# Prologue reordering: first group's transposed activations split by channel chunk, with query projection and weight staging moved earlier

A Trainium2 kernel in raw Bass, reviewed for correctness before it was run.

## The reference

~~~python
import numpy as np
import jax
import jax.numpy as jnp
def _softmax(x, axis=-1):
    return jax.nn.softmax(x, axis=axis)
def _gelu(x):
    return jax.nn.gelu(x, approximate=True)
def _silu(x):
    return jax.nn.silu(x)
def _sigmoid(x):
    return jax.nn.sigmoid(x)
def _layernorm(x, axis=-1, eps=1e-05):
    m = jnp.mean(x, axis=axis, keepdims=True)
    v = jnp.var(x, axis=axis, keepdims=True)
    return (x - m) / jnp.sqrt(v + eps)
def _scatter_add(tgt, idx, src, axis=0):
    return tgt.at[idx].add(src)
def _segment_sum(src, seg, n):
    return jax.ops.segment_sum(src, seg, n)
kernel_name = 'mk_adaln_d1_jaxref_r2_58bae6'
def setup_inputs(seed: int=0):
    np.random.seed(seed)
    _w = jnp.asarray
    def _L0_attn_setup():
        import jax, jax.numpy as jnp
        import numpy as np
        B, T, D, H = (4, 512, 512, 16)
        key = jax.random.key(seed)
        ks = jax.random.split(key, 7)
        x = jax.random.normal(ks[0], (B, T, D), dtype=jnp.float32)
        scale = 0.02
        Wq = jax.random.normal(ks[1], (D, D), dtype=jnp.float32) * scale
        Wk = jax.random.normal(ks[2], (D, D), dtype=jnp.float32) * scale
        Wv = jax.random.normal(ks[3], (D, D), dtype=jnp.float32) * scale
        bq = jax.random.normal(ks[4], (D,), dtype=jnp.float32) * scale
        bk = jax.random.normal(ks[5], (D,), dtype=jnp.float32) * scale
        bv = jax.random.normal(ks[6], (D,), dtype=jnp.float32) * scale
        temperature = jnp.ones((H, 1, 1), dtype=jnp.float32)
        return {'x': x, 'Wq': Wq, 'bq': bq, 'Wk': Wk, 'bk': bk, 'Wv': Wv, 'bv': bv, 'temperature': temperature}
    _L0_attn_in = _L0_attn_setup()
    def _L0_ffn_setup():
        import jax, jax.numpy as jnp
        import numpy as np
        CAPACITY_FACTOR = 0.5
        key = jax.random.key(seed)
        ks = jax.random.split(key, 5)
        B, S, D, F = (4, 2048, 512, 2048)
        scale_in = 1.0 / np.sqrt(D)
        scale_ff = 1.0 / np.sqrt(F)
        return {'hidden_states': jax.random.normal(ks[0], (B, S, D), dtype=jnp.float32), 'w_router': jax.random.normal(ks[1], (D,), dtype=jnp.float32) * scale_in, 'W1': jax.random.normal(ks[2], (D, F), dtype=jnp.float32) * scale_in, 'b1': jnp.zeros((F,), dtype=jnp.float32), 'W2': jax.random.normal(ks[3], (F, D), dtype=jnp.float32) * scale_ff, 'b2': jnp.zeros((D,), dtype=jnp.float32)}
    _L0_ffn_in = _L0_ffn_setup()
    _L0_c = _w((lambda *s: np.random.randn(*s).astype(np.float32) * 0.05)(8, 512))
    _L0_wmod = _w((lambda *s: np.random.randn(*s).astype(np.float32) * 0.05)(512, 6 * 512) * 512 ** (-0.5))
    _d = {'L0_attn_x': _L0_attn_in['x'], 'L0_attn_Wq': _L0_attn_in['Wq'], 'L0_attn_bq': _L0_attn_in['bq'], 'L0_attn_Wk': _L0_attn_in['Wk'], 'L0_attn_bk': _L0_attn_in['bk'], 'L0_attn_Wv': _L0_attn_in['Wv'], 'L0_attn_bv': _L0_attn_in['bv'], 'L0_attn_temperature': _L0_attn_in['temperature'], 'L0_ffn_w_router': _L0_ffn_in['w_router'], 'L0_ffn_W1': _L0_ffn_in['W1'], 'L0_ffn_b1': _L0_ffn_in['b1'], 'L0_ffn_W2': _L0_ffn_in['W2'], 'L0_ffn_b2': _L0_ffn_in['b2'], 'L0_c': _L0_c, 'L0_wmod': _L0_wmod}
    _x0 = _d['L0_attn_x']
    _d['L0_attn_x'] = jax.random.normal(jax.random.fold_in(jax.random.key(seed), 1), (8, 1024, 512), dtype=_x0.dtype)
    del _x0
    return _d
def reference(L0_attn_x, L0_attn_Wq, L0_attn_bq, L0_attn_Wk, L0_attn_bk, L0_attn_Wv, L0_attn_bv, L0_attn_temperature, L0_ffn_w_router, L0_ffn_W1, L0_ffn_b1, L0_ffn_W2, L0_ffn_b2, L0_c, L0_wmod):
    def _L0_attn_ref(x, Wq, bq, Wk, bk, Wv, bv, temperature):
        import jax, jax.numpy as jnp
        import numpy as np
        B, T, D, H = (4, 512, 512, 16)
        b, t, d = x.shape
        h = temperature.shape[0]
        dh = d // h
        q = (x @ Wq + bq).reshape(b, h, dh, t)
        k = (x @ Wk + bk).reshape(b, h, dh, t)
        v = (x @ Wv + bv).reshape(b, h, dh, t)
        attn = jnp.einsum('bhdt,bhds->bhts', k, v) * temperature
        attn = jax.nn.softmax(attn, axis=-1)
        out = jnp.einsum('bhdt,bhts->bhds', q, attn)
        return out.reshape(b, t, d)
    def _L0_ffn_ref(hidden_states, w_router, W1, b1, W2, b2):
        import jax, jax.numpy as jnp
        import numpy as np
        CAPACITY_FACTOR = 0.5
        B, S, D = hidden_states.shape
        k = int(S * CAPACITY_FACTOR)
        scores = jnp.einsum('bsd,d->bs', hidden_states, w_router)
        top_scores, top_idx = jax.lax.top_k(scores, k)
        weights = jax.nn.sigmoid(top_scores)
        selected = jnp.take_along_axis(hidden_states, top_idx[:, :, None], axis=1)
        h = jax.nn.gelu(jnp.einsum('bkd,df->bkf', selected, W1) + b1)
        processed = jnp.einsum('bkf,fd->bkd', h, W2) + b2
        update = weights[:, :, None] * processed
        def scatter_one(xb, ib, ub):
            return xb.at[ib].add(ub)
        output = jax.vmap(scatter_one)(hidden_states, top_idx, update)
        return output
    x = L0_attn_x
    mod = (_silu(L0_c) @ L0_wmod).reshape(L0_c.shape[0], 6, 1, -1)
    sa, ca, ga, sb, cb, gb = (mod[:, 0], mod[:, 1], mod[:, 2], mod[:, 3], mod[:, 4], mod[:, 5])
    ga = (2 * (ga >= 0) - 1) * jnp.maximum(jnp.abs(ga), 0.25)
    gb = (2 * (gb >= 0) - 1) * jnp.maximum(jnp.abs(gb), 0.25)
    h = _layernorm(x, axis=-1) * (1 + ca) + sa
    x = x + ga * _L0_attn_ref(h, L0_attn_Wq, L0_attn_bq, L0_attn_Wk, L0_attn_bk, L0_attn_Wv, L0_attn_bv, L0_attn_temperature)
    h = _layernorm(x, axis=-1) * (1 + cb) + sb
    x = x + gb * _L0_ffn_ref(h, L0_ffn_w_router, L0_ffn_W1, L0_ffn_b1, L0_ffn_W2, L0_ffn_b2)
    return x
_drawn_inputs = setup_inputs
def setup_inputs(seed=0):
    import zlib
    import numpy as np
    out = dict(_drawn_inputs(seed))
    spreads = {'L0_attn_temperature': (1.0, 0.6), 'L0_ffn_b1': (0.0, 0.8), 'L0_ffn_b2': (0.0, 0.711)}
    factors = {'L0_attn_Wq': 6.634,
     'L0_attn_bq': 8.0,
     'L0_attn_Wk': 7.442,
     'L0_attn_bk': 8.0,
     'L0_attn_Wv': 7.631,
     'L0_attn_bv': 8.0}
    for name, (base, spread) in spreads.items():
        noise = np.random.default_rng([zlib.crc32(name.encode()), seed]).standard_normal(out[name].shape)
        drawn = base * np.exp(spread * noise) if base else spread * noise
        out[name] = jnp.asarray(drawn.astype(out[name].dtype))
    for name, factor in factors.items():
        out[name] = (out[name] * factor).astype(out[name].dtype)
    return out
~~~

## The kernel before

This version passed the check below.

Parts that the change does not touch are left out, as marked.

~~~python
from contextlib import ExitStack
import concourse.bass as bass
from concourse import mybir
P = 128
B, T, D = 8, 1024, 512
H = 16
DH = D // H
F = 2048
KEEP = T // 2
CC = D // P
FC = F // P
HG = P // DH
TG = HG * DH * 2
SUBS = 2
PAIRS = SUBS * (T // P)
GB = T // TG
NG = B * GB
NQ = T // P
WS = 64.0
EPS = 1e-5
SLOTS = 3
PROBS = 8
BIG = 1.0e6
GATE_MIN = 0.25
TB = T // P
KT = KEEP // P
ALU = mybir.AluOpType
ACT = mybir.ActivationFunctionType
AX = mybir.AxisListType
# ... lines 30 to 33 left out
AHEAD = 2 * SUBS
class Ranks:
    def __init__(self, nc, ctx):
        def sb(name, shape, dt=F32):
            return ctx.enter_context(nc.sbuf_tensor(name, shape, dt))
        def sem(name):
            return ctx.enter_context(nc.semaphore(name))
# ... lines 41 to 63 left out
COUNTS = 3 * TB - 1
RANK_STEPS = 4
# ... lines 66 to 97 left out
def block_phases(nc, x, w_qkv, b_qkv, temperature, w_router, w_ffn, c, w_mod, out, h_rows, mod_rows, sel_rows, score_rows, r):
# ... lines 99 to 107 left out
    with ExitStack() as ctx:
        def sb(name, shape, dt):
            return ctx.enter_context(nc.sbuf_tensor(name, shape, dt))
        def pb(name, shape):
            return ctx.enter_context(nc.psum_tensor(name, shape, F32))
        def sem(name):
            return ctx.enter_context(nc.semaphore(name))
        W_LEN, H_LEN, S_LEN, KV_LEN = 2 * CC * D, 2 * CC * 2 * P, 2 * HG * 2 * D, 4 * D
# ... lines 116 to 212 left out
        ff2_pe = sem("ff2_pe")
        acc_out = sem("acc_out")
        s_gbb2 = sem("s_gbb2")
        y_gates = sem("y_gates")
        y_base = sem("y_base")
        y_done = sem("y_done")
        s_out = [sem(f"s_out{i}") for i in range(2)]
        s_c = sem("s_c")
        s_bk = sem("s_bk")
        s_in = sem("s_in")
        s_w = [sem(f"s_w{i}") for i in range(3)]
        s_wa = [sem(f"s_wa{i}") for i in range(CC)]
        s_wb = [sem(f"s_wb{i}") for i in range(CC)]
        s_x = [sem(f"s_x{i}") for i in range(4)]
        s_ga = sem("s_ga")
        s_rows = sem("s_rows")
        s_modst = sem("s_modst")
        s_stk = [[[sem(f"s_stk{k}{i}{s}") for s in range(SUBS)] for i in range(2)] for k in range(2)]
        s_st = [sem(f"s_st{i}") for i in range(2)]
# ... lines 232 to 291 left out
        LATE_MODS = ((2, 0), (5, 3), (4, 1), (3, 2))
        UNITS = 2 * PAIRS
        RING = UNITS + 1
        T_AT = 20
        LAG = 4
# ... lines 297 to 308 left out
        ALL_PAIRS = NG * PAIRS + LAG
        ALL_FREED = SLOTS + NG * RING
        LAST = B - 1
        KEPT_AT = (6, 9, 12, 14)
        ORDER = range(B)
        KEPT_FROM = (FC - CC, FC - CC - 1)
# ... lines 315 to 324 left out
        def _(sp):
            for i in range(2):
                sp.sem_inc(s_st[i], 16)
            def load_x(i, n):
                for h2 in range(2):
                    for t in range(2):
                        at = DH * (2 * h2 + t)
                        sp.dma_start(xt[i][at:at + DH], x_g[n, h2, t]).then_inc(s_x[i], 16)
            def stage_w(k, w):
                sp.dma_start(w_stage[k], w.rearrange("(c p) n -> p c n", p=P)).then_inc(s_w[k], 16)
            load_x(0, 0)
            for cc in range(CC):
                sp.dma_start(wa_stage[:, cc], w_mod[cc * P:(cc + 1) * P, 0:2 * D]).then_inc(s_wa[cc], 16)
            sp.dma_start(bk_stage, bk.partition_broadcast(P)).then_inc(s_bk, 16)
            sp.dma_start(temp_all[:], temperature.rearrange("h a b -> (h a b)").partition_broadcast(P)).then_inc(s_bk, 16)
            stage_w(0, Wk)
            load_x(1, 1)
            stage_w(1, Wv)
            sp.dma_start(v_bias[:], bv.partition_broadcast(P)).then_inc(s_in, 16)
            with nc.allow_non_contiguous_dma(reason="512 biases, once"):
                sp.dma_start(bq_col[:], bq.rearrange("(c p) -> p c", p=P)).then_inc(s_in, 16)
            stage_w(2, Wq)
            for cc in range(CC):
                sp.dma_start(wb_stage[cc], w_mod[cc * P:(cc + 1) * P, 2 * D:6 * D]).then_inc(s_wb[cc], 16)
            load_x(2, 2)
            sp.dma_start(router_row[:], w_router.partition_broadcast(P)).then_inc(s_in, 16)
            def replicate(m_par, k, split_count, heads=range(HG)):
                src, parts = ((k16, (0, 0, 1, 1)), (v16, (0, 1, 0, 1)))[k]
                sp.wait_ge(kv_split, split_count)
                for hq in heads:
                    for blk in range(P // DH):
                        sp.dma_start(stacks[m_par][DH * blk:DH * (blk + 1), k, hq, :],
                                     src[DH * hq:DH * (hq + 1), parts[blk], :]).then_inc(s_stk[k][m_par][hq // 2], 16)
            def store_rows(n, par):
                for h2 in range(2):
# ... lines 360 to 379 left out
            def load_scores(bat):
                sp.dma_start(r.srow[:], score_rows[bat].partition_broadcast(P)).then_inc(r.s_srow, 16)
            def load_kept(n):
                with nc.allow_non_contiguous_dma(reason="number and weight of 512 tokens"):
                    sp.wait_ge(r.s_sel, 16 * TB * (n + 1))
                    sp.dma_start(kept[:, n % 2], sel_b[n]).then_inc(s_kept[n % 2], 16)
            def load_weights(j):
# ... lines 387 to 391 left out
                if j >= 2:
                    sp.wait_ge(w_lo, j - 1)
                sp.dma_start(stage[:, j % 2], src).then_inc(s_stage[j], 16)
            def body(b, last):
                ahead = [number(b * GB + g + 3 if g + 3 < GB else ((b + 1) % B) * GB + (g + 3) % GB) for g in range(GB)]
                before = [number(b * GB + g - 1 if g >= 1 else ((b + B - 1) % B) * GB + GB - 1) for g in range(GB)]
                batch_before = number((b + B - 1) % B)
                for g in range(GB):
                    if g == 0:
                        sp.wait_ge(acc_free, b * (GB * SUBS) + 2)
                        sp.dma_start(rows[:, 0, :], mod_rows[b, 0].partition_broadcast(P)).then_inc(s_ga, 16)
                    if last and g == 0:
                        sp.wait_ge(s_sc, 16 * (B - 1))
# ... lines 405 to 423 left out
                    if g == 0:
                        for j in range(1, 4):
                            sp.dma_start(rows[:, j, :], mod_rows[b, j].partition_broadcast(P)).then_inc(s_rows, 16)
                    if g == 1:
                        store_scores(batch_before)
# ... lines 429 to 432 left out
            sp.wait_ge(pv_done, ALL_PAIRS)
            sp.dma_start(b2_row, b2.partition_broadcast(P)).then_inc(s_b, 16)
            sp.dma_start(gb_row[:, 0], mod_rows[0, 3].partition_broadcast(P)).then_inc(s_gb[0], 16)
            for j in range(4, 7):
                load_weights(j)
            for n in ORDER:
# ... lines 439 to 449 left out
                if n + 1 < B:
                    if n >= 1:
                        sp.wait_ge(s_gbb2, n)
                    sp.dma_start(gb_row[:, (n + 1) % 2], mod_rows[n + 1, 3].partition_broadcast(P)).then_inc(s_gb[(n + 1) % 2], 16)
            for i in range(2):
                sp.wait_ge(s_st[i], 128 * (NG // 2 + i) + 16)
# ... lines 456 to 459 left out
        def _(pe):
            def scores_of(b, g, p, h2):
                v = ring_at(p, h2)
                hq, i = 2 * (p // NQ) + h2, p % NQ
                pe.wait_ge(slot_free, freed(b, g, v))
                for half in range(2):
                    mm = nc.tensor.matmul(slot(g, v)[:, half * D:(half + 1) * D],
                                          stacks[g % 2][:, 0, hq, i * P:(i + 1) * P],
                                          stacks[g % 2][:, 1, hq, half * D:(half + 1) * D], start=True, stop=True)
                mm.then_inc(score_pe, 1)
            def kv_slice(par, kk, dst=pj[:]):
                w, p = (wk16, wv16)[kk // 2], kk % 2
                terms = [(cc, a, z) for cc in range(CC) for a, z in ((0, 0), (1, 0), (0, 1))]
                for t, (cc, a, z) in enumerate(terms):
                    mm = nc.tensor.matmul(dst, hT16[par][:, a, cc, p * P:(p + 1) * P], w[:, z, cc, :],
                                          start=(t == 0), stop=(t == len(terms) - 1))
                    if t in (3, 7):
                        yield
                mm.then_inc(kv_pe, 1)
            def q_slice(par, s, dst=pj[:]):
                for ci in range(2):
                    co = 2 * s + ci
                    terms = [(cc, a, z) for cc in range(CC) for a, z in ((0, 0), (1, 0), (0, 1))]
                    for t, (cc, a, z) in enumerate(terms):
# ... lines 484 to 488 left out
                mm.then_inc(q_pe, 1)
            def transposes(dst):
                for cc in range(CC):
                    for s in range(SUBS):
                        mm = nc.tensor.transpose(dst[:, (cc * SUBS + s) * P:(cc * SUBS + s + 1) * P],
                                                 xhat[:, s, cc * P:(cc + 1) * P], ident[:])
                mm.then_inc(t_pe, 1)
            def whole(piece):
                for _ in piece:
                    pass
# ... lines 499 to 512 left out
            def first_modulation(cc):
# ... lines 514 to 517 left out
                mm.then_inc(s_mod, 1)
            def late_modulation(cc):
                pe.wait_ge(s_wb[cc], 16)
                for i, (j, _) in enumerate(LATE_MODS):
                    mm = nc.tensor.matmul(late_ps[DH * i:DH * (i + 1), :], cT[:, cc, :], wb_stage[cc][:, (j - 2) * D:(j - 1) * D],
                                          start=(cc == 0), stop=(cc == CC - 1))
                mm.then_inc(s_mod, 1)
            def keys_or_values(kk):
                if kk % 2 == 0:
                    pe.wait_ge(s_wsplit, 2 + kk)
                whole(kv_slice(0, kk, kv_first[kk]))
            pe.wait_ge(s_ctc, 1)
            for cc in range(CC):
                first_modulation(cc)
            pe.wait_ge(s_first, 1)
            for k in range(2):
                mm = nc.tensor.transpose(first_t[:, k * P:(k + 1) * P], first_sb[:, k * P:(k + 1) * P], ident[:])
            mm.then_inc(s_ct, 1)
            pe.wait_ge(s_xhat, 1)
            transposes(sc[:, 2, :])
            pe.wait_ge(acc_free, 1)
            for s in range(SUBS):
                for _ in range(2):
                    nc.tensor.matmul(acc[:], ident[:], xhat[:, s, :], start=True, stop=True)
            pe.wait_ge(s_ht, 1)
            for kk in range(4):
                keys_or_values(kk)
            late_modulation(0)
            late_modulation(1)
            pe.wait_ge(t_evac, 1)
            pe.wait_ge(s_xhat, 2)
            transposes(sc[:, 2, :])
            late_modulation(2)
            late_modulation(3)
            pe.wait_ge(kv_evac, 4)
            pe.wait_ge(s_wsplit, 6)
            whole(q_slice(0, 0, q_first[0]))
            whole(q_slice(0, 1, q_first[1]))
            pe.wait_ge(s_table, 1)
            pe.wait_ge(qn_done, 1)
            products(NQ)
            def transpose_kept(n, cc, dst):
                if cc == 0:
                    pe.wait_ge(s_gh[n % 2], 16 * KT * (n // 2 + 1))
                for kt in range(KT):
                    mm = nc.tensor.transpose(dst[:, kt * P:(kt + 1) * P], hs[n % 2][:, kt, cc * P:(cc + 1) * P], ident[:])
                mm.then_inc(ft_pe, 1)
            def body(b, last):
                for g in range(GB):
                    n4 = b * (GB * 4) + 4 * (g + 1)
# ... lines 568 to 570 left out
                    for p in range(PAIRS):
# ... lines 572 to 588 left out
                        elif p < 12:
                            if p % 3 == 0:
                                if p == 0:
                                    pe.wait_ge(s_ht, b * GB + g + 2)
                                    pe.wait_ge(q_evac, n2)
                                else:
                                    pe.wait_ge(kv_evac, n4 + p // 3)
                                piece = kv_slice(nxt, p // 3)
                                next(piece)
# ... lines 598 to 601 left out
                        elif p % 2 == 0:
                            if p == 12:
                                pe.wait_ge(kv_evac, n4 + 4)
                            else:
                                pe.wait_ge(q_evac, n2 + 1)
# ... lines 607 to 610 left out
                        if 2 * p + 2 == T_AT and not (last and g >= GB - 2):
                            pe.wait_ge(s_xhat, b * GB + g + 3)
                            pe.wait_ge(slot_free, freed(b, g, T_AT))
                            transposes(slot(g, T_AT))
# ... lines 615 to 664 left out
        def _(act):
# ... lines 666 to 668 left out
            act.wait_ge(s_ct, 1)
            nc.scalar.activation(c_exp[:], pj[:, 0:CC * B].rearrange("p (c b) -> p c b", c=CC), ACT.Exp, scale=-1.0).then_inc(s_ce, 1)
            act.wait_ge(s_mod, CC)
            nc.scalar.activation(first_sb[:], first_ps, ACT.Identity).then_inc(s_first, 1)
            act.wait_ge(s_bk, 2 * 16)
            for hq in range(HG):
                part = slice(DH * hq, DH * (hq + 1))
                a = nc.scalar.activation(temp_col[part], temp_all[part].rearrange("p (g q) -> p q g", q=HG)[:, hq], ACT.Identity)
            a.then_inc(s_temp, 1)
            def evac_kv(g, kk, count, free, src=pj[:]):
                act.wait_ge(kv_pe, count)
                if free is not None:
                    act.wait_ge(kv_split, free)
                nc.scalar.activation(kv32[kk % 2][:], src, ACT.Identity,
                                     scale=tempw_col[:, g:g + 1] if kk < 2 else 1.0 / WS).then_inc(kv_evac, 1)
            def evac_t(src, count):
                act.wait_ge(t_pe, count)
                for cc in range(CC):
                    a = nc.scalar.activation(hT32[:, cc, :].rearrange("q (t h d) -> q h t d", t=2, h=HG),
                                             src[:, cc * 2 * P:(cc + 1) * 2 * P].rearrange("q (h t d) -> q h t d", t=2, h=HG),
                                             ACT.Identity, bias=mod_now[:, CC + cc:CC + cc + 1], scale=mod_now[:, cc:cc + 1])
                return a
            def evac_q(par, s, count, src=pj[:]):
                act.wait_ge(q_pe, count)
                for ci in range(2):
                    cc = 2 * s + ci
                    a = nc.scalar.activation(qT[par][:, cc, :], src[:, ci * 2 * P:(ci + 1) * 2 * P], ACT.Identity,
                                             bias=bq_col[:, cc:cc + 1], scale=1.0 / WS)
                a.then_inc(q_evac, 1)
            def exp_unit(b, g, p, h2, entries=1):
                u = 2 * p + h2
                act.wait_ge(max_done, unit_no(b, g, u))
                if h2 == 0:
                    act.wait_ge(pv_done, pair_no(b, g, p))
                nc.scalar.activation(probs[:, u % PROBS, :], slot(g, ring_at(p, h2)), ACT.Exp,
                                     bias=nmax[:, u % PROBS:u % PROBS + 1],
                                     accum_out=rsum[:, (u // 4) % 2, u % 4:u % 4 + 1]).then_inc(slot_free, entries)
            act.wait_ge(s_now, 1)
            evac_t(sc[:, 2, :], 1).then_inc(t_evac, 1)
            act.wait_ge(s_bias, 2)
            for kk in range(2):
                evac_kv(0, kk, kk + 1, None, kv_first[kk])
            act.wait_ge(s_w[2], 16)
            act.wait_ge(s_wsplit, 4)
            nc.scalar.activation(wq16[:, 0], w_stage[2], ACT.Identity, scale=WS).then_inc(s_wsplit, 1)
            act.wait_ge(kv_split, 4)
            for blk in range(P // DH):
                act.dma_start(stacks[0][DH * blk:DH * (blk + 1), 1, 0, :], v16[0:DH, blk % 2, :]).then_inc(s_stk[1][0][0], 16)
            act.wait_ge(s_ht, 1)
            evac_t(sc[:, 2, :], 2).then_inc(t_evac, 1)
            act.wait_ge(s_mod, 2 * CC)
            act.wait_ge(s_one, 2)
            nc.scalar.activation(mod_b, late_ps, ACT.Identity, bias=one_row[:, 0:1]).then_inc(s_modc, 1)
            act.wait_ge(s_in, 3 * 16)
            for i in range(2):
                evac_q(0, i, i + 1, q_first[i])
            nc.scalar.activation(warm[:], warm[:], ACT.Identity).then_inc(slot_free, SLOTS - 1)
            def high_part(j):
                k = j // 2
                act.wait_ge(s_stage[j], 16)
                if j % 2 == 0:
                    dst = w1_16[:, 0, :, k * D:(k + 1) * D]
                else:
                    dst = w2_16[:, 0, 4 * k:4 * (k + 1), :]
                nc.scalar.activation(dst, stage[:, j % 2], ACT.Identity, scale=WS).then_inc(w_hi, 1)
            def kept_high(n, cc, src):
                act.wait_ge(ft_pe, nth(n, CC, cc + 1))
                nc.scalar.activation(fT16[n % 2][0][:, cc, :], src, ACT.Identity).then_inc(ft_hi, 1)
            def body(b, last):
                for g in range(GB):
# ... lines 739 to 741 left out
                    for p in range(PAIRS):
# ... lines 743 to 761 left out
                        if 2 * p + 2 == T_AT and not no_entry:
                            if g == 2:
                                nc.scalar.activation(mod_now[:], mod_table[:, b + 1, :], ACT.Identity).then_inc(s_now, 1)
                                act.wait_ge(s_now, b + 2)
                            act.wait_ge(s_ht, b * GB + g + 2)
                            evac_t(slot(g, T_AT), b * GB + g + 3).then_inc(slot_free, 1)
            with act.Fori(0, B - 1) as b:
                body(b, False)
# ... lines 770 to 774 left out
            HIGH_AT = {2: 3, 4: 4, 6: 5, 7: 6, 9: 7}
# ... lines 776 to 792 left out
        def _(dve):
# ... lines 794 to 804 left out
            nc.vector.memset(qn[:], 0.0).then_inc(qn_done, 1)
            nc.vector.memset(acc[:], 0.0).then_inc(acc_free, 1)
            dve.wait_ge(s_ce, 1)
            nc.vector.tensor_scalar(c_exp[:], c_exp[:], 1.0, None, ALU.add).then_inc(s_v, 1)
            dve.wait_ge(s_v, 1)
            nc.vector.reciprocal(c_exp[:], c_exp[:]).then_inc(s_v, 1)
            dve.wait_ge(s_v, 2)
            nc.vector.tensor_tensor(cT[:, :, 0:B], pj[:, 0:CC * B].rearrange("p (c b) -> p c b", c=CC), c_exp[:], ALU.mult).then_inc(s_ctc, 1)
            def wait_alone(s, count):
                dve.wait_ge(s, count)
# ... lines 815 to 840 left out
            def split_w(k, w16):
                dve.wait_ge(s_w[k], 16)
                nc.vector.tensor_scalar(w16[:, 0], w_stage[k], WS, None, ALU.mult).then_inc(s_wsplit, 1)
                dve.wait_ge(s_wsplit, 2 * k + 1)
                nc.vector.scalar_tensor_tensor(out=w16[:, 1], in0=w_stage[k], scalar=WS, in1=w16[:, 0],
                                               op0=ALU.mult, op1=ALU.subtract).then_inc(s_wsplit, 1)
            split_w(0, wk16)
            dve.wait_ge(s_temp, 1)
            nc.vector.tensor_scalar(tempw_col[:], temp_col[:], 1.0 / WS, None, ALU.mult).then_inc(s_bias, 1)
            for g in range(GB):
                last = nc.vector.tensor_scalar(k_bias[:, g, :], bk_stage, temp_col[:, g:g + 1], None, ALU.mult)
            last.then_inc(s_bias, 1)
            dve.wait_ge(s_xhat, 1)
            for s in range(SUBS):
                stats_of_x(1, s, 64)
            aggregate(2)
            dve.wait_ge(s_ht, 1)
            split_w(1, wv16)
            dve.wait_ge(s_in, 3 * 16)
            for kk in (2, 3):
                dve.wait_ge(kv_split, kk - 1)
                dve.wait_ge(kv_pe, kk + 1)
                dve.wait_ge(kv_evac, kk)
                nc.vector.scalar_tensor_tensor(out=kv32[kk % 2], in0=kv_first[kk], scalar=1.0 / WS, in1=v_bias[:],
                                               op0=ALU.mult, op1=ALU.add).then_inc(kv_evac, 1)
                dve.wait_ge(kv_evac, kk + 1)
                part = v16[:, :, (kk - 2) * D:(kk - 1) * D]
                nc.vector.tensor_copy(part[:, 0], kv32[kk % 2]).then_inc(v_hi, 1)
                dve.wait_ge(v_hi, kk - 1)
                dve.wait_ge(kv_split, kk)
                nc.vector.tensor_tensor(part[:, 1], kv32[kk % 2], part[:, 0], ALU.subtract).then_inc(kv_split, 1)
            dve.wait_ge(s_wsplit, 5)
            nc.vector.scalar_tensor_tensor(out=wq16[:, 1], in0=w_stage[2], scalar=WS, in1=wq16[:, 0],
                                           op0=ALU.mult, op1=ALU.subtract).then_inc(s_wsplit, 1)
            def row_max(b, g, p, h2):
                u = 2 * p + h2
                dve.wait_ge(score_pe, unit_no(b, g, u))
                nc.vector.tensor_reduce(nmax[:, u % PROBS:u % PROBS + 1], slot(g, ring_at(p, h2)), AX.X, ALU.max,
                                        negate=True).then_inc(max_done, 1)
            dve.wait_ge(s_wsplit, 6)
            dve.wait_ge(s_modc, 1)
            gates = mod_b[0:2 * DH]
            nc.vector.tensor_scalar(sign, gates, 0.0, 2.0, ALU.is_ge, ALU.mult).then_inc(s_v, 1)
            nc.vector.scalar_tensor_tensor(out=size, in0=gates, scalar=-1.0, in1=gates, op0=ALU.mult, op1=ALU.max).then_inc(s_v, 1)
            dve.wait_ge(s_v, 4)
            nc.vector.tensor_scalar(sign, sign, -1.0, None, ALU.add).then_inc(s_v, 1)
            dve.wait_ge(s_v, 5)
            nc.vector.scalar_tensor_tensor(out=gates, in0=size, scalar=GATE_MIN, in1=sign,
                                           op0=ALU.max, op1=ALU.mult).then_inc(s_modv, 1)
            def dot_router(s, b, g):
                nc.vector.scalar_tensor_tensor(out=dot_out[:, s], in0=hbuf[:, (g + 1) % 2, s, :], scalar=1.0, in1=router_row[:],
                                               op0=ALU.mult, op1=ALU.mult,
                                               accum_out=scores[:, bass.ds(b * (2 * GB) + 2 * g + s + SUBS, 1)]).then_inc(s_dot, 1)
            def gated(b, g, s):
                dve.wait_ge(pv_done, pair_no(b, g, s * NQ + NQ - 1) + LAG)
                if g == 0 and s == 0:
                    dve.wait_ge(s_ga, b * 16 + 16)
                nc.vector.tensor_tensor(x2[g % 2][:, s, :], acc[:], rows[:, 0, :], ALU.mult).then_inc(acc_free, 1)
            def stats_of_x2(b, g, s):
                dve.wait_ge(x2_done, b * GB + g + 1)
# ... lines 901 to 906 left out
            def q_over_sums(b, g, quad):
# ... lines 908 to 914 left out
                at = (i // CC) * P + s * 2 * DH
                nc.vector.tensor_tensor(
                    qn[:, par], qT[g % 2][:, i % CC:i % CC + 2, at:at + 2 * DH].rearrange("p c (h j) -> p c h j", j=DH),
                    rinv[:, par, :].rearrange("p (c h) -> p c h", c=2).unsqueeze(3).broadcast_to([P, 2, 2, DH]),
                    ALU.mult).then_inc(qn_done, 1)
            dve.wait_ge(s_xhat, 2)
            for s in range(SUBS):
                stats_of_x(2, s, 64)
            aggregate(3)
            dve.wait_ge(r.s_const, 2)
            nc.vector.tensor_copy(r.tokens[:, :, 0], r.tok_i[:]).then_inc(s_tok, 1)
            def weights(part, count):
                dve.wait_ge(s_exps, count)
                nc.vector.tensor_scalar(r.e_neg[:, part], r.e_neg[:, part], 1.0, None, ALU.add).then_inc(s_tok, 1)
                dve.wait_ge(s_tok, 2 * count)
                nc.vector.reciprocal(r.tokens[:, part, 1], r.e_neg[:, part]).then_inc(s_tok, 1)
            def low_part(j):
                k = j // 2
                dve.wait_ge(w_hi, j + 1)
# ... lines 934 to 937 left out
                nc.vector.scalar_tensor_tensor(out=lo, in0=stage[:, j % 2], scalar=WS, in1=hi, op0=ALU.mult,
                                               op1=ALU.subtract).then_inc(w_lo, 1)
            def numbers(n):
                dve.wait_ge(s_kept[n % 2], 16 * (n // 2 + 1))
                nc.vector.tensor_copy(kept_i[:, n % 2], kept[:, n % 2, :, 0]).then_inc(s_ids, 1)
            def kept_low(n, cc, src):
                dve.wait_ge(ft_hi, nth(n, CC, cc + 1))
                nc.vector.tensor_tensor(fT16[n % 2][1][:, cc, :], src, fT16[n % 2][0][:, cc, :], ALU.subtract).then_inc(ft_lo, 1)
            def rank_first(g, p):
                if g == 0 and p == 6:
# ... lines 948 to 968 left out
            def body(b, last):
                for g in range(GB):
                    load = not (last and g >= GB - 3)
                    end = last and g == GB - 1
                    for p in range(PAIRS):
# ... lines 974 to 991 left out
                        if (p == 9 or p == 13) and load:
                            if p == 9:
                                dve.wait_ge(s_xhat, b * GB + g + 3)
                            stats_of_x((g + 3) % 4, (p - 9) // 4, b * 64 + 64 * ((g + 3) // 4 + 1))
                        if p == 14 and load:
# ... lines 997 to 1024 left out
            def update_parts(n):
# ... lines 1026 to 1030 left out
                dve.wait_ge(s_gb[par], 16 * (n // 2 + 1))
                nc.vector.tensor_tensor(gb_b2[:], gb_row[:, par], b2_row, ALU.mult).then_inc(s_gbb2, 1)
                for kt in range(KT):
                    nc.vector.tensor_scalar(y[par][:, kt, :], gb_row[:, par], kept[:, par, kt, 1:2], None, ALU.mult).then_inc(y_gates, 1)
                dve.wait_ge(s_gbb2, n + 1)
                dve.wait_ge(s_gbs[par], 16 * KT * (n // 2 + 1))
                for kt in range(KT):
                    nc.vector.scalar_tensor_tensor(out=bs[par][:, kt, :], in0=gb_b2[:], scalar=kept[:, par, kt, 1:2],
                                                   in1=bs[par][:, kt, :], op0=ALU.mult, op1=ALU.add).then_inc(y_base, 1)
            def update_scaled(n, kt):
                par = n % 2
                dve.wait_ge(ff2_pe, nth(n, KT, kt + 1))
                dve.wait_ge(y_gates, nth(n, KT, kt + 1))
                nc.vector.scalar_tensor_tensor(out=y[par][:, kt, :], in0=ff2[kt], scalar=1.0 / WS, in1=y[par][:, kt, :],
                                               op0=ALU.mult, op1=ALU.mult).then_inc(acc_out, 1)
            def update_added(n, kt):
                par = n % 2
# ... lines 1048 to 1050 left out
            LOW_AT = {2: 2, 4: 3, 5: 4, 7: 5, 9: 6, 10: 7}
            TILES_AT = {0: (0, 1), 1: (2, 3), 2: (4,), 3: (5, 6), 4: (7,)}
            for n in ORDER:
                for f in range(FC):
# ... lines 1055 to 1057 left out
                    dve.wait_ge(g_hi, q + 1)
                    nc.vector.tensor_tensor(g16[:, q % 3, 1, :], g32[:, f % 2, :], g16[:, q % 3, 0, :], ALU.subtract).then_inc(g_split, 1)
                    if n and f == 1:
                        for kt in range(KT):
# ... lines 1062 to 1098 left out
        def _(pool):
            nc.gpsimd.memset(ident[:], 0.0).then_inc(s_id, 1)
            pool.wait_ge(s_id, 1)
            nc.gpsimd.affine_select(out=ident[:], in_=ident[:], compare_op=ALU.not_equal, fill=1.0, base=0,
                                    pattern=[[-1, P]], channel_multiplier=1).then_inc(s_id, 1)
            pool.wait_ge(s_const, 2)
            nc.gpsimd.memset(scores[:], 0.0)
            nc.gpsimd.memset(r.earlier[:], 1.0).then_inc(r.s_const, 1)
            pool.wait_ge(r.s_const, 1)
            for j in range(P // DH):
                h2, t = j // 2, j % 2
# ... lines 1110 to 1114 left out
            last.then_inc(r.s_const, 1)
            pool.wait_ge(r.s_const, 2)
            nc.gpsimd.memset(rows[:], 0.0)
            nc.gpsimd.memset(x2[1][:], 0.0)
            nc.gpsimd.memset(xt[3][:], 0.0).then_inc(s_zero, 1)
            def wait_alone(s, count):
                pool.wait_ge(s, count)
                pool.sem_inc(s_idle, 1)
            def normed(dst, src, mv, var, nmean, rstd, s_agg, s_var, s_r, s_out, count):
                wait_alone(s_agg, count)
                nc.gpsimd.tensor_scalar(nmean[:], mv[:, :, 0], -1.0, None, ALU.mult)
                nc.gpsimd.tensor_scalar(var[:], mv[:, :, 1], EPS, None, ALU.add).then_inc(s_var, 1)
                pool.wait_ge(s_var, count)
                nc.gpsimd.tensor_tensor(rstd[:], var[:], minus_half[:], ALU.pow).then_inc(s_r, 1)
                wait_alone(s_r, count)
                for s in range(SUBS):
                    last = nc.gpsimd.tensor_scalar(dst[:, s, :], src[:, s, :], nmean[:, s:s + 1], rstd[:, s:s + 1], ALU.add, ALU.mult)
                last.then_inc(s_out, 1)
            def split_hT(par, count, evacuated):
                wait_alone(*evacuated)
                nc.gpsimd.tensor_scalar(hT16[par][:, 0], hT32[:], 1.0, 1.0, ALU.mult, ALU.mult).then_inc(s_hi, 1)
                pool.wait_ge(s_hi, count)
                nc.gpsimd.tensor_tensor(hT16[par][:, 1], hT32[:], hT16[par][:, 0], ALU.subtract).then_inc(s_ht, 1)
            def split_kv(g, kk, count, own):
                dst = (k16, v16)[kk // 2][:, :, (kk % 2) * D:(kk % 2 + 1) * D]
                row = k_bias[:, g, :] if kk < 2 else v_bias[:]
                pool.wait_ge(kv_evac, count)
                nc.gpsimd.tensor_tensor(kv32[kk % 2][:], kv32[kk % 2][:], row, ALU.add).then_inc(kv_bias, 1)
                wait_alone(kv_bias, own)
                nc.gpsimd.tensor_scalar(dst[:, 0], kv32[kk % 2][:], 1.0, 1.0, ALU.mult, ALU.mult).then_inc(kv_hi, 1)
                pool.wait_ge(kv_hi, own)
                nc.gpsimd.tensor_tensor(dst[:, 1], kv32[kk % 2][:], dst[:, 0], ALU.subtract).then_inc(kv_split, 1)
            def normed_x(i, count):
                normed(xhat, xt[i], mv1, var1, nmean1, rstd1, s_agg1, s_var1, s_r1, s_xhat, count)
            normed_x(0, 1)
            split_hT(0, 1, (t_evac, 1))
            pool.wait_ge(s_bias, 2)
            for kk in range(2):
                split_kv(0, kk, kk + 1, kk + 1)
            pool.wait_ge(t_pe, 1)
            normed_x(1, 2)
            split_hT(1, 2, (t_evac, 2))
            def residual(b, g):
                x2_b = x2[(g + 1) % 2]
                pool.wait_ge(acc_free, b * (GB * SUBS) + g * SUBS + 2)
                nc.gpsimd.tensor_tensor(x2_b[:], x2_b[:], xt[(g + 3) % 4][:], ALU.add).then_inc(x2_done, 1)
            def normed_before(b, g):
                par = (g + 1) % 2
                pool.wait_ge(s_st[par], b * (128 * GB // 2) + 128 * (g // 2) + 16)
                normed(hbuf[:, par], x2[par], mv2, var2, nmean2, rstd2, s_agg2, s_var2, s_r2, s_xh2, b * GB + g + 1)
            def times_row(dst, a, row, op, done):
                nc.gpsimd.tensor_tensor(dst, a, rows[:, row:row + 1, :].broadcast_to([P, SUBS, D]), op).then_inc(s_hm, 1)
                pool.wait_ge(s_hm, done)
            def h_times(b, g):
                h = hbuf[:, (g + 1) % 2]
                if g == 1:
                    pool.wait_ge(s_rows, b * 48 + 48)
                pool.wait_ge(s_xh2, b * GB + g + 1)
                times_row(h, h, 1, ALU.mult, b * (3 * GB) + 3 * g + 1)
            def h_plus(b, g):
# ... lines 1175 to 1179 left out
            def base_plus(b, g):
                par = (g + 1) % 2
                nc.gpsimd.tensor_tensor(base[:, par], base[:, par], x2[par][:], ALU.add).then_inc(post_done, 1)
            def behind_qn(b, g, j):
                wait_alone(qn_done, b * (GB * PAIRS // 2) + g * (PAIRS // 2) + j + 2)
            pool.wait_ge(s_modst, 4 * 16)
            for k in range(2):
                pool.wait_ge(s_stk[k][0][1], 128)
            def gather_h(n, src):
                par = n % 2
                wait_alone(s_ids, n + 1)
                for kt in range(KT):
                    nc.gpsimd.indirect_dma_start(hs[par][:, kt, :], None, src,
                                                 bass.IndirectOffsetOnAxis(kept_i[:, par, kt:kt + 1], 0)).then_inc(s_gh[par], 16)
            def gather_base(par, src):
                for kt in range(KT):
                    nc.gpsimd.indirect_dma_start(bs[par][:, kt, :], None, src,
                                                 bass.IndirectOffsetOnAxis(kept_i[:, par, kt:kt + 1], 0)).then_inc(s_gbs[par], 16)
            def body(b, last):
                for g in range(GB):
# ... lines 1200 to 1205 left out
                    if prep:
                        pool.wait_ge(t_pe, b * GB + g + 2)
                        normed_x((g + 2) % 4, n3)
                    behind_qn(b, g, 1)
# ... lines 1210 to 1272 left out
def bass_adaln_block(nc, x, Wq, bq, Wk, bk, Wv, bv, temperature, w_router, W1, b1, W2, b2, c, wmod, out):
    h_rows = nc.dram_tensor("h_rows", (B * T, D), F32, kind="Internal").ap()
    mod_rows = nc.dram_tensor("mod_rows", (B, 4, D), F32, kind="Internal").ap()
    sel_rows = nc.dram_tensor("sel_rows", (B * KEEP, 2), F32, kind="Internal").ap()
    score_rows = nc.dram_tensor("score_rows", (B, T), F32, kind="Internal").ap()
# ... lines 1278 to 1281 left out
_INS = ['L0_attn_x', 'L0_attn_Wq', 'L0_attn_bq', 'L0_attn_Wk', 'L0_attn_bk', 'L0_attn_Wv', 'L0_attn_bv', 'L0_attn_temperature',
        'L0_ffn_w_router', 'L0_ffn_W1', 'L0_ffn_b1', 'L0_ffn_W2', 'L0_ffn_b2', 'L0_c', 'L0_wmod']
def kernel(**inputs):
# ... lines 1285 to 1290 left out
    for name in _INS:
        a = _np.ascontiguousarray(inputs[name])
        arrays[f"in_{name}"] = a
        args.append(nc.dram_tensor(f"in_{name}", a.shape, _mybir.dt.from_np(a.dtype), kind="ExternalInput").ap())
    args.append(nc.dram_tensor("out_0", (B, T, D), F32, kind="ExternalOutput").ap())
# ... lines 1296 to 1299 left out
~~~

## The change

The change shortens the time before the first scores. The first group's normalised, transposed activations are evacuated and split into high and low float16 parts one channel chunk at a time, so the first key projection can start on chunk 0 while later chunks are still in preparation. The query projection and its evacuation move ahead of the second group's transposes and the late modulation, and the low part of `Wq` is made between the two value pieces. DMA issue order follows the new order of need, and the router row gets its own semaphore so that nothing early waits for it.

~~~diff
--- before.py
+++ after.py
@@ -218,8 +218,12 @@
         y_done = sem("y_done")
         s_out = [sem(f"s_out{i}") for i in range(2)]
         s_c = sem("s_c")
         s_bk = sem("s_bk")
+        s_rt = sem("s_rt")
+        t_part = sem("t_part")
+        h_hi = sem("h_hi")
+        h_part = sem("h_part")
         s_in = sem("s_in")
         s_w = [sem(f"s_w{i}") for i in range(3)]
         s_wa = [sem(f"s_wa{i}") for i in range(CC)]
         s_wb = [sem(f"s_wb{i}") for i in range(CC)]
@@ -334,21 +338,21 @@
                 sp.dma_start(w_stage[k], w.rearrange("(c p) n -> p c n", p=P)).then_inc(s_w[k], 16)
             load_x(0, 0)
             for cc in range(CC):
                 sp.dma_start(wa_stage[:, cc], w_mod[cc * P:(cc + 1) * P, 0:2 * D]).then_inc(s_wa[cc], 16)
+            stage_w(0, Wk)
             sp.dma_start(bk_stage, bk.partition_broadcast(P)).then_inc(s_bk, 16)
             sp.dma_start(temp_all[:], temperature.rearrange("h a b -> (h a b)").partition_broadcast(P)).then_inc(s_bk, 16)
-            stage_w(0, Wk)
             load_x(1, 1)
             stage_w(1, Wv)
+            stage_w(2, Wq)
             sp.dma_start(v_bias[:], bv.partition_broadcast(P)).then_inc(s_in, 16)
             with nc.allow_non_contiguous_dma(reason="512 biases, once"):
                 sp.dma_start(bq_col[:], bq.rearrange("(c p) -> p c", p=P)).then_inc(s_in, 16)
-            stage_w(2, Wq)
             for cc in range(CC):
                 sp.dma_start(wb_stage[cc], w_mod[cc * P:(cc + 1) * P, 2 * D:6 * D]).then_inc(s_wb[cc], 16)
             load_x(2, 2)
-            sp.dma_start(router_row[:], w_router.partition_broadcast(P)).then_inc(s_in, 16)
+            sp.dma_start(router_row[:], w_router.partition_broadcast(P)).then_inc(s_rt, 16)
             def replicate(m_par, k, split_count, heads=range(HG)):
                 src, parts = ((k16, (0, 0, 1, 1)), (v16, (0, 1, 0, 1)))[k]
                 sp.wait_ge(kv_split, split_count)
                 for hq in heads:
@@ -466,12 +470,14 @@
                     mm = nc.tensor.matmul(slot(g, v)[:, half * D:(half + 1) * D],
                                           stacks[g % 2][:, 0, hq, i * P:(i + 1) * P],
                                           stacks[g % 2][:, 1, hq, half * D:(half + 1) * D], start=True, stop=True)
                 mm.then_inc(score_pe, 1)
-            def kv_slice(par, kk, dst=pj[:]):
+            def kv_slice(par, kk, dst=pj[:], parts=False):
                 w, p = (wk16, wv16)[kk // 2], kk % 2
                 terms = [(cc, a, z) for cc in range(CC) for a, z in ((0, 0), (1, 0), (0, 1))]
                 for t, (cc, a, z) in enumerate(terms):
+                    if parts and t % 3 == 0:
+                        pe.wait_ge(h_part, cc + 1)
                     mm = nc.tensor.matmul(dst, hT16[par][:, a, cc, p * P:(p + 1) * P], w[:, z, cc, :],
                                           start=(t == 0), stop=(t == len(terms) - 1))
                     if t in (3, 7):
                         yield
@@ -524,9 +530,9 @@
                 mm.then_inc(s_mod, 1)
             def keys_or_values(kk):
                 if kk % 2 == 0:
                     pe.wait_ge(s_wsplit, 2 + kk)
-                whole(kv_slice(0, kk, kv_first[kk]))
+                whole(kv_slice(0, kk, kv_first[kk], kk == 0))
             pe.wait_ge(s_ctc, 1)
             for cc in range(CC):
                 first_modulation(cc)
             pe.wait_ge(s_first, 1)
@@ -536,26 +542,23 @@
             pe.wait_ge(s_xhat, 1)
             transposes(sc[:, 2, :])
             pe.wait_ge(acc_free, 1)
             for s in range(SUBS):
-                for _ in range(2):
-                    nc.tensor.matmul(acc[:], ident[:], xhat[:, s, :], start=True, stop=True)
-            pe.wait_ge(s_ht, 1)
+                nc.tensor.matmul(acc[:], ident[:], xhat[:, s, :], start=True, stop=True)
             for kk in range(4):
                 keys_or_values(kk)
-            late_modulation(0)
-            late_modulation(1)
-            pe.wait_ge(t_evac, 1)
-            pe.wait_ge(s_xhat, 2)
-            transposes(sc[:, 2, :])
-            late_modulation(2)
-            late_modulation(3)
-            pe.wait_ge(kv_evac, 4)
+            pe.wait_ge(kv_evac, 2)
             pe.wait_ge(s_wsplit, 6)
             whole(q_slice(0, 0, q_first[0]))
             whole(q_slice(0, 1, q_first[1]))
+            pe.wait_ge(t_part, CC)
+            pe.wait_ge(s_xhat, 2)
+            transposes(sc[:, 2, :])
+            for cc in range(CC):
+                late_modulation(cc)
             pe.wait_ge(s_table, 1)
             pe.wait_ge(qn_done, 1)
+            pe.wait_ge(kv_evac, 4)
             products(NQ)
             def transpose_kept(n, cc, dst):
                 if cc == 0:
                     pe.wait_ge(s_gh[n % 2], 16 * KT * (n // 2 + 1))
@@ -680,14 +683,16 @@
                 if free is not None:
                     act.wait_ge(kv_split, free)
                 nc.scalar.activation(kv32[kk % 2][:], src, ACT.Identity,
                                      scale=tempw_col[:, g:g + 1] if kk < 2 else 1.0 / WS).then_inc(kv_evac, 1)
-            def evac_t(src, count):
+            def evac_t(src, count, parts=False):
                 act.wait_ge(t_pe, count)
                 for cc in range(CC):
                     a = nc.scalar.activation(hT32[:, cc, :].rearrange("q (t h d) -> q h t d", t=2, h=HG),
                                              src[:, cc * 2 * P:(cc + 1) * 2 * P].rearrange("q (h t d) -> q h t d", t=2, h=HG),
                                              ACT.Identity, bias=mod_now[:, CC + cc:CC + cc + 1], scale=mod_now[:, cc:cc + 1])
+                    if parts:
+                        a.then_inc(t_part, 1)
                 return a
             def evac_q(par, s, count, src=pj[:]):
                 act.wait_ge(q_pe, count)
                 for ci in range(2):
@@ -703,9 +708,9 @@
                 nc.scalar.activation(probs[:, u % PROBS, :], slot(g, ring_at(p, h2)), ACT.Exp,
                                      bias=nmax[:, u % PROBS:u % PROBS + 1],
                                      accum_out=rsum[:, (u // 4) % 2, u % 4:u % 4 + 1]).then_inc(slot_free, entries)
             act.wait_ge(s_now, 1)
-            evac_t(sc[:, 2, :], 1).then_inc(t_evac, 1)
+            evac_t(sc[:, 2, :], 1, parts=True)
             act.wait_ge(s_bias, 2)
             for kk in range(2):
                 evac_kv(0, kk, kk + 1, None, kv_first[kk])
             act.wait_ge(s_w[2], 16)
@@ -713,16 +718,16 @@
             nc.scalar.activation(wq16[:, 0], w_stage[2], ACT.Identity, scale=WS).then_inc(s_wsplit, 1)
             act.wait_ge(kv_split, 4)
             for blk in range(P // DH):
                 act.dma_start(stacks[0][DH * blk:DH * (blk + 1), 1, 0, :], v16[0:DH, blk % 2, :]).then_inc(s_stk[1][0][0], 16)
+            act.wait_ge(s_in, 2 * 16)
+            for i in range(2):
+                evac_q(0, i, i + 1, q_first[i])
             act.wait_ge(s_ht, 1)
             evac_t(sc[:, 2, :], 2).then_inc(t_evac, 1)
             act.wait_ge(s_mod, 2 * CC)
             act.wait_ge(s_one, 2)
             nc.scalar.activation(mod_b, late_ps, ACT.Identity, bias=one_row[:, 0:1]).then_inc(s_modc, 1)
-            act.wait_ge(s_in, 3 * 16)
-            for i in range(2):
-                evac_q(0, i, i + 1, q_first[i])
             nc.scalar.activation(warm[:], warm[:], ACT.Identity).then_inc(slot_free, SLOTS - 1)
             def high_part(j):
                 k = j // 2
                 act.wait_ge(s_stage[j], 16)
@@ -855,10 +860,10 @@
                 stats_of_x(1, s, 64)
             aggregate(2)
             dve.wait_ge(s_ht, 1)
             split_w(1, wv16)
-            dve.wait_ge(s_in, 3 * 16)
-            for kk in (2, 3):
+            dve.wait_ge(s_in, 2 * 16)
+            def value_piece(kk):
                 dve.wait_ge(kv_split, kk - 1)
                 dve.wait_ge(kv_pe, kk + 1)
                 dve.wait_ge(kv_evac, kk)
                 nc.vector.scalar_tensor_tensor(out=kv32[kk % 2], in0=kv_first[kk], scalar=1.0 / WS, in1=v_bias[:],
@@ -868,11 +873,13 @@
                 nc.vector.tensor_copy(part[:, 0], kv32[kk % 2]).then_inc(v_hi, 1)
                 dve.wait_ge(v_hi, kk - 1)
                 dve.wait_ge(kv_split, kk)
                 nc.vector.tensor_tensor(part[:, 1], kv32[kk % 2], part[:, 0], ALU.subtract).then_inc(kv_split, 1)
+            value_piece(2)
             dve.wait_ge(s_wsplit, 5)
             nc.vector.scalar_tensor_tensor(out=wq16[:, 1], in0=w_stage[2], scalar=WS, in1=wq16[:, 0],
                                            op0=ALU.mult, op1=ALU.subtract).then_inc(s_wsplit, 1)
+            value_piece(3)
             def row_max(b, g, p, h2):
                 u = 2 * p + h2
                 dve.wait_ge(score_pe, unit_no(b, g, u))
                 nc.vector.tensor_reduce(nmax[:, u % PROBS:u % PROBS + 1], slot(g, ring_at(p, h2)), AX.X, ALU.max,
@@ -920,8 +927,9 @@
             dve.wait_ge(s_xhat, 2)
             for s in range(SUBS):
                 stats_of_x(2, s, 64)
             aggregate(3)
+            dve.wait_ge(s_rt, 16)
             dve.wait_ge(r.s_const, 2)
             nc.vector.tensor_copy(r.tokens[:, :, 0], r.tok_i[:]).then_inc(s_tok, 1)
             def weights(part, count):
                 dve.wait_ge(s_exps, count)
@@ -1146,15 +1154,21 @@
                 nc.gpsimd.tensor_tensor(dst[:, 1], kv32[kk % 2][:], dst[:, 0], ALU.subtract).then_inc(kv_split, 1)
             def normed_x(i, count):
                 normed(xhat, xt[i], mv1, var1, nmean1, rstd1, s_agg1, s_var1, s_r1, s_xhat, count)
             normed_x(0, 1)
-            split_hT(0, 1, (t_evac, 1))
+            for cc in range(CC):
+                pool.wait_ge(t_part, cc + 1)
+                nc.gpsimd.tensor_scalar(hT16[0][:, 0, cc], hT32[:, cc], 1.0, 1.0, ALU.mult, ALU.mult).then_inc(h_hi, 1)
+                pool.wait_ge(h_hi, cc + 1)
+                nc.gpsimd.tensor_tensor(hT16[0][:, 1, cc], hT32[:, cc], hT16[0][:, 0, cc], ALU.subtract).then_inc(h_part, 1)
+            wait_alone(h_part, CC)
+            pool.sem_inc(s_ht, 1)
             pool.wait_ge(s_bias, 2)
             for kk in range(2):
                 split_kv(0, kk, kk + 1, kk + 1)
             pool.wait_ge(t_pe, 1)
             normed_x(1, 2)
-            split_hT(1, 2, (t_evac, 2))
+            split_hT(1, 2, (t_evac, 1))
             def residual(b, g):
                 x2_b = x2[(g + 1) % 2]
                 pool.wait_ge(acc_free, b * (GB * SUBS) + g * SUBS + 2)
                 nc.gpsimd.tensor_tensor(x2_b[:], x2_b[:], xt[(g + 3) % 4][:], ALU.add).then_inc(x2_done, 1)
~~~

## The check

The check is the build for the chip, then a run in the instruction-level simulator with its race detector on. The run must end, and the outputs must be finite and agree with the reference within bounds. The ways it can end:

A. it passes
B. a data race: two accesses to the same memory (SBUF, PSUM or DRAM) that nothing orders, a PSUM bank conflict among them
C. a semaphore race: a wait that different increments can meet, or an increment or clear that is not ordered with a wait and can change what the wait sees
D. deadlock or hang: instructions wait on each other for ever, whether the build finds the cycle, the simulator stops, or the run times out
E. NaN or inf turns up in an output or on the way
F. wrong values: finite, but they differ from the reference by more than the check allows
G. a read of memory that was never written or still holds another tile's data, or an access out of bounds
H. the build refuses the kernel: no space, an operand or instruction that the hardware rules do not allow, or a check of the builder such as low-precision accumulation
I. the chip stops the program with an error

## The review, before the run

**Chunked split of group 0.** ACT does `a.then_inc(t_part, 1)` per chunk, reaching 4. Pool waits `t_part >= cc + 1`, writes the high part (`h_hi` to cc+1), waits for it, then writes the low part (`h_part` to cc+1). PE waits `h_part >= cc + 1` at t = 0, 3, 6, 9 of the first `kv_slice`. Slices kk = 1..3 and the query slices follow on the same engine. `wait_alone(h_part, CC)` precedes `pool.sem_inc(s_ht, 1)`, so `s_ht` = 1 still means the whole of `hT16[0]`. ACT waits for it before rewriting `hT32`. Safe.

**PSUM slot 2.** PE waits `t_part >= CC` and `s_xhat >= 2` before the second `transposes(sc[:, 2, :])`. All four ACT reads are then done. Safe.

**`kv_first` against `q_first`.** The PE wait drops from `kv_evac` 4 to 2 before the query slices. `s_wsplit` 6 also proves `value_piece(2)` is past, so only `kv_first[3]` can still be unread. The definition of `q_first` is not shown. The choice of 2 fits sharing with `kv_first[0]` and `kv_first[1]`. A small race risk remains. `late_ps` was already disjoint from these banks, because the old order never waited for its evacuation before the query slices.

**DVE/ACT/PE cycle.** `value_piece(2)` needs `kv_split` 1 then 2, `kv_pe` 3 and `kv_evac` 2. ACT raises `s_wsplit` to 5 before it waits for `kv_split` 4. DVE then makes 6 and runs `value_piece(3)`. PE has already issued all four kv slices. No cycle.

**DMA semaphores.** `s_in` now counts two DMAs, and both visible waits are 32. `router_row` has `s_rt`, waited at 16 before any `dot_router`. Safe.

**`t_evac`.** The first evacuation no longer increments it. The second makes it 1, and Pool's call was changed to `(t_evac, 1)`. PE's old `t_evac` wait is gone. Consistent.

**`s_hi`, the place that deserves the least trust.** `split_hT` is unchanged: its first instruction does `.then_inc(s_hi, 1)`, then comes `pool.wait_ge(s_hi, count)`.

Before, `split_hT(0, 1, ...)` took `s_hi` to 1, and `split_hT(1, 2, ...)` took it to 2 and waited for 2. Now the first call is replaced by a loop that increments `h_hi`. Only `s_ht` is made up by hand, with `pool.sem_inc(s_ht, 1)`. Nothing in the change makes up `s_hi`.

The next call is `split_hT(1, 2, (t_evac, 1))`:
- Its inputs do arrive. `normed_x(1, 2)` gives `s_xhat` 2, PE transposes, and ACT evacuates, so `t_evac` is 1.
- The high-part `tensor_scalar` runs and `s_hi` goes from 0 to 1.
- Pool then waits for `s_hi >= 2`. The only increment in sight is that same instruction, and later calls sit behind this wait in Pool's own stream.

A hidden increment would have to be new, since the old counts were exact: the first call waited for 1. The hunk offsets account for every changed line, so there is none.

Pool stops for good, and `s_ht` stays at 1. In body g = 0, p = 0, PE waits `s_ht >= b * GB + g + 2` = 2 and stops. ACT, DVE and SP starve behind it. The repair is `pool.sem_inc(s_hi, 1)` next to the one for `s_ht`, or passing `split_hT` a separate `s_hi` count one lower, in the body's calls too.

**Numerics and shapes.** Chunk slices `hT16[0][:, a, cc]` and `hT32[:, cc]` match in shape. The arithmetic is unchanged. Halving the warm-up matmuls into `acc` changes no result.

A 3%, B 4%, C 1%, D 89%, E 0.5%, F 1%, G 0.5%, H 0.5%, I 0.5%.

Forecast: D

## The result

The version deadlocked.

~~~text
DeadlockException: Deadlock detected!
simulate(): machine quiescent with 7 timeline(s) still parked — deadlock:
  core 0 I-11933: parked on SemWait { wait: SyncWait { sync_type: semaphore, id: 207, ant_name: Some("s_hi"), wait_mode: sem_ge_imm, wait_value: Some(2), wait_reg: None }, receive_overhead_ns: 35 }
  core 0 I-11936: parked on DeviceAcquire { device: Engine { engine: Pool, component: WAIT_STAGE }, role: OTHER, parts: DeviceParts { mask: 65535, mode: 0 } }
  core 0 I-13340: parked on SemWait { wait: SyncWait { sync_type: semaphore, id: 222, ant_name: Some("acc_free"), wait_mode: sem_ge_reg, wait_value: None, wait_reg: Some("SP_tmp_129") }, receive_overhead_ns: 0 }
  core 0 I-13383: parked on SemWait { wait: SyncWait { sync_type: semaphore, id: 208, ant_name: Some("s_ht"), wait_mode: sem_ge_reg, wait_value: None, wait_reg: Some("PE_tmp_976") }, receive_overhead_ns: 12 }
  core 0 I-7238: parked on SemWait { wait: SyncWait { sync_type: semaphore, id: 217, ant_name: Some("max_done"), wait_mode: sem_ge_reg, wait_value: None, wait_reg: Some("Activation_tmp_7234") }, receive_overhead_ns: 4 }
  core 0 I-9097: parked on SemWait { wait: SyncWait { sync_type: semaphore, id: 216, ant_name: Some("score_pe"), wait_mode: sem_ge_reg, wait_value: None, wait_reg: Some("DVE_tmp_9094") }, receive_overhead_ns: 7 }
  core 0 I-9099: parked on DeviceAcquire { device: Engine { engine: DVE, component: WAIT_STAGE }, role: OTHER, parts: DeviceParts { mask: 65535, mode: 0 } }
  Core 0: PL waits for an instruction of its own.
  The program has branches, so an instruction said to be still to come may never run.
  Core 0: PL is stuck at I-11933 (TensorTensor, kernel.py:1145): s_hi (Sem207) is 1 and must be >= 2. PL I-12071 (TensorScalarPtr, kernel.py:1143) would add 1, but comes 66 instructions after this wait, on the same engine; 5 more instructions would add to it.
  Core 0: PE is stuck at I-13383 (FusedRegOps, just before kernel.py:480): s_ht (Sem208) is 1 and must be >= 2. PL I-11933 (TensorTensor, kernel.py:1145) would add 1, but PL is stuck at it; 6 more instructions would add to it.
  Core 0: ACT is stuck at I-7238 (RegisterAlu, just before kernel.py:708): max_done (Sem217) is 2 and must be >= 3. DVE I-9077 (TensorReduce, kernel.py:885) adds 1 on each pass of its loop, and DVE is stuck in that loop at I-9097; 255 more instructions would add to it.
[cut]
~~~

## The repair

A later version passed the same check. Against the failing version:

~~~diff
--- before.py
+++ after.py
@@ -1155,18 +1155,19 @@
             def normed_x(i, count):
                 normed(xhat, xt[i], mv1, var1, nmean1, rstd1, s_agg1, s_var1, s_r1, s_xhat, count)
             normed_x(0, 1)
             for cc in range(CC):
                 pool.wait_ge(t_part, cc + 1)
                 nc.gpsimd.tensor_scalar(hT16[0][:, 0, cc], hT32[:, cc], 1.0, 1.0, ALU.mult, ALU.mult).then_inc(h_hi, 1)
                 pool.wait_ge(h_hi, cc + 1)
                 nc.gpsimd.tensor_tensor(hT16[0][:, 1, cc], hT32[:, cc], hT16[0][:, 0, cc], ALU.subtract).then_inc(h_part, 1)
             wait_alone(h_part, CC)
+            pool.sem_inc(s_hi, 1)
             pool.sem_inc(s_ht, 1)
             pool.wait_ge(s_bias, 2)
             for kk in range(2):
                 split_kv(0, kk, kk + 1, kk + 1)
             pool.wait_ge(t_pe, 1)
             normed_x(1, 2)
             split_hT(1, 2, (t_evac, 1))
             def residual(b, g):
                 x2_b = x2[(g + 1) % 2]
~~~

## Why

**The fault.** `split_hT` counts its own high parts on `s_hi`. Its `tensor_scalar` ends in `.then_inc(s_hi, 1)`, and the next line is `pool.wait_ge(s_hi, count)`. The callers pass absolute counts, so the call with count 2 relies on an earlier call having left `s_hi` at 1.

Before the change, `split_hT(0, 1, (t_evac, 1))` was that earlier call. The change replaces it with a loop over `cc` that increments `h_hi` and `h_part`. Of the totals the call used to leave behind, it keeps the one on `s_idle` through `wait_alone(h_part, CC)` and restores the one on `s_ht` with `pool.sem_inc(s_ht, 1)`. Nothing restores `s_hi`.

**How the stop comes about.** In Pool's code order:

- The chunk loop runs to the end, then `wait_alone(h_part, CC)`, then `s_ht` goes to 1. `s_hi` is still 0.
- `split_hT(1, 2, (t_evac, 1))` gets past its wait on `t_evac`. Its `tensor_scalar` takes `s_hi` from 0 to 1.
- The `tensor_tensor` that follows must wait for `s_hi >= 2`.

The tool reports this at I-11933: "s_hi (Sem207) is 1 and must be >= 2". It also finds the next increment, at I-12071, "66 instructions after this wait, on the same engine". The waiter stands before its only remaining suppliers in one in-order stream, so the wait can never be met.

**The other engines.** I-11933 is also the instruction that would raise `s_ht` to 2. With GB = 4, PE's `pe.wait_ge(s_ht, b * GB + g + 2)` asks for 2 at b = 0, g = 0. The tool shows PE at `s_ht` 1, needing 2.

DVE is parked on `score_pe`, which PE raises. ACT is parked on `max_done`, which DVE raises. A wait on `acc_free` with register `SP_tmp_129` is parked too; apart from the start value, the code shown raises `acc_free` only in DVE's `gated`. These are consequences of Pool's stop.

**The repair.** One line does it: `pool.sem_inc(s_hi, 1)` beside the increment of `s_ht`. `s_hi` is then 1 before `split_hT(1, 2, ...)`, and its `tensor_scalar` makes it 2.

This is a cure. The value 2 still cannot be reached until that `tensor_scalar` has finished, so the wait still orders the high part before the subtraction that reads it. Later calls find the totals they found before the change. The repair contains no other changed line.

**What the rest of the change contributed.** Nothing to this failure. The new DMA order, `s_rt`, the earlier query slices, the lowered `kv_evac` wait, the moved value piece and the renumbered `t_evac` all stand unaltered in the version that passed. That run includes the race detector, so it also answers the doubt about `kv_first` and `q_first`, as far as this check reaches.

**Not settled.** The report is cut, so it does not print the counts on which DVE and SP were waiting. No run is shown of the other remedy, a separate and lower `s_hi` count passed to every `split_hT` call.

## On a chip

The same stop is to be expected on a chip: the wait for `s_hi` at 2 precedes, in Pool's own stream, every remaining instruction that could raise it, so this is no mere objection of a checker. The Trainium skill's page on debugging hangs lists unsatisfiable semaphore waits among the usual causes of a kernel hang and describes how an execute that outlives its timeout is reported. This rests on the code and that page; no chip run is shown.

## The review in hindsight

The review named the letter, the semaphore and the wait that failed. The deciding step was to list what the deleted call `split_hT(0, 1, ...)` used to leave behind, and to look for each item in its replacement: `s_ht` is "made up by hand", while "Nothing in the change makes up `s_hi`".

It then counted from 0 to 1 against a wait for 2. It also closed the two ways out. A later call could not help, because it sits behind the wait on the same engine. A hidden increment could not exist, because the old counts were exact and the diff accounts for every changed line.

The tool's report agrees on the value 1, the needed 2, PE's wait on `s_ht`, and ACT, DVE and SP being parked as well. The first repair it proposed is the one that was made. The small race risk it kept for `kv_evac` 2 did not show up in the version that passed, which still has that line.

## What to carry to other kernels

When a call to a helper is replaced by code written out in place, list every semaphore the helper increments, the ones it uses only inside itself included, and check that the replacement leaves each at the same total, or that the later counts are lowered to match. Absolute wait counts in later calls depend on those totals. A wait that is one short, with every remaining supplier behind it on the same in-order engine, never ends. Restoring the total with a plain increment is sound only if the awaited value still cannot be reached before the instruction whose completion the wait is there for has finished.
